# A change to a kernel

A Trainium2 kernel in raw Bass. Each change is traced through the code before it is run; then its result is given, and at the end why.

## The inputs

From the reference program:

~~~python
kernel_name = 'mk_adj_seq_d1_adj_512_87d4fe'
~~~

The reference program's inputs, by name, type and shape:

~~~text
x: float32 [8192, 512]
adj: int32 [8192, 8192]
L0_gnn_W: float32 [512, 64]
L0_gnn_a: float32 [128, 1]
L0_gnn_fc_w: float32 [512, 64]
L0_gnn_fc_b: float32 [512]
L0_gnn_ln1_g: float32 [512]
L0_gnn_ln1_b: float32 [512]
L0_gnn_ln2_g: float32 [512]
L0_gnn_ln2_b: float32 [512]
L0_gnn_fc1_w: float32 [1024, 512]
L0_gnn_fc1_b: float32 [1024]
L0_gnn_fc2_w: float32 [512, 1024]
L0_gnn_fc2_b: float32 [512]
~~~

## The kernel

This version passes the check below. Parts that the changes do not touch are left out, as marked.

~~~python
from contextlib import ExitStack
import numpy as np
import concourse.bass as bass
from concourse import mybir
ALU = mybir.AluOpType
ACT = mybir.ActivationFunctionType
AX_X = mybir.AxisListType.X
F32 = mybir.dt.float32
F32R = mybir.dt.float32r
BF16 = mybir.dt.bfloat16
I32 = mybir.dt.int32
P = 128
N = 8192
D = 512
F = D // 8
FE = F + 2
HID = 2 * D
SLOPE = 0.2
EPS = 1e-5
KT = D // P
HT = HID // P
NT = N // P
BLK = 512
NB = N // BLK
TB = BLK // P
PAIR = 2
NQ = NT // PAIR
RA = 4
RM = 2
RX = 4
SUB = 256
NS = BLK // SUB
TS = SUB // P
GROUP_CHAIN = 2
EPI_CHAIN = 6
MLP_CHAIN = 2
FC1_AT = (0, 0, 1, 2, 4, 6, 7, 9)
GELU_AT = (0, 1, 3, 6, 6, 9, 10, 11)
SPLIT_AT = (2, 4, 4, 7, 10, 11, 12, 13)
FC2_AT = (3, 6, 7, 9, 11, 11, 13, 14)
FC_AT = (5, 8)
X2_AT = (6, 9)
XN_AT = (6, 12)
XT_AT = (9, 12)
HI_AT = (10, 14)
LO_AT = (11, 15)
Y_AT = 15
STORE_AT = 5
LOAD_AT = 6
BIAS_AT = 6
HALF = NQ // NS
WT = NT // 4
WEIGHTS_AT = (0, 1, 3, 5)
STAGE1_AT = 10
BIAS_MM_AT = 13
FC1_PREP_AT = 14
STAGE2_AT = 22
FC2_PREP_AT = 23
ROWS_AT = 29
BIAS3_AT = 31
def gat_layer(nc, x, adj_tiles, w, w_t, a, fc_wt, fc_b, ln1_g, ln1_b, ln2_g, ln2_b,
              fc1_wt, fc1_b, fc2_wt, fc2_b, ident_in, out):
    ctx = ExitStack()
    with ctx:
        def sb(name, shape, dt):
            return ctx.enter_context(nc.sbuf_tensor(name, shape, dt))
        def bank(name):
            return ctx.enter_context(nc.psum_tensor(name, [P, 512], F32))
        def sem(name):
            return ctx.enter_context(nc.semaphore(name))
        def early(names, shape):
            with ExitStack() as own:
                return [own.enter_context(nc.sbuf_tensor(name, shape, F32))[:, :, :] for name in names]
        xin = early([f"xin{i}" for i in range(RX)], [P, TB, D])
        wpos = sb("wpos", [P, NT, 2 * F], F32R)
        wneg = sb("wneg", [P, NT, 2 * F], F32R)
        full = early(["full_pos", "full_neg"], [P, NT, F])
        fc1_hi = sb("fc1_hi", [P, KT, HID], F32R)
        fc1_lo = sb("fc1_lo", [P, KT, HID], F32R)
        fc2_hi = sb("fc2_hi", [P, HT, D], F32R)
        fc2_lo = sb("fc2_lo", [P, HT, D], F32R)
        mpos = sb("mpos", [P, RM, PAIR * BLK], F32R)
        mneg = sb("mneg", [P, RM, PAIR * BLK], F32R)
# ... lines 84 to 93 left out
        mean_wh = sb("mean_wh", [P, 1], F32)
        fc1_bias = sb("fc1_bias", [P, HT], F32)
        stats_2 = sb("stats_2", [P, 2, TB, 6], F32)
        mv_2 = sb("mv_2", [P, 2, TB, 2], F32)
# ... lines 98 to 101 left out
        KIB = 256
        arena = sb("arena", [P, 46 * KIB], F32)
        def part(start, kib):
            return arena[:, start * KIB:(start + kib) * KIB]
        stage = part(28, 16)
        stage1 = stage.rearrange("p (k n) -> p k n", k=KT)
        stage2 = stage.rearrange("p (k n) -> p k n", k=HT)
        ht = part(16, 8).rearrange("p (k n) -> p k n", k=KT)
        w_rows = part(24, 2)[0:F, :]
        wh_all = part(26, 16).rearrange("p (t f) -> p t f", t=NT)
        sact = part(24, 2)[0:NT, 0:3 * P].rearrange("p (c n) -> p c n", c=3)
        adj_ring = part(0, 16).bitcast(I32).rearrange("p (r n) -> p r n", r=RA)
        sign_ring = part(16, 4).bitcast(BF16).rearrange("p (r n) -> p r n", r=RM)
        s_bc = part(20, 4).rearrange("p (r n) -> p r n", r=2)
        a_bc = part(24, 2)
        c_bc = part(26, 2)
        comb = part(28, 2)
        x2 = [part(30 + 4 * i, 4).rearrange("p (t n) -> p t n", t=TS) for i in range(2)]
        xn = part(38, 2)
        tmp = xn
        gl = part(40, 2).rearrange("p (r n) -> p r n", r=2)
        fcb_bc = part(42, 2)
        tail3 = part(40, 1).bitcast(BF16)[0:3, :]
        bias3 = part(44, 1).bitcast(BF16)
        ones3 = part(45, 1).bitcast(BF16)[:, 0:P]
        small = part(42, 4)
        wsb = small[:, 0:KT * FE].rearrange("p (k f) -> p k f", k=KT)
        a2 = sb("a2", [F, 2], F32)
        g1 = sb("g1", [P, KT], F32)
        b1 = sb("b1", [P, KT], F32)
        g2 = sb("g2", [P, KT], F32)
        b2 = sb("b2", [P, KT], F32)
        fc1b = sb("fc1b", [P, HT], F32)
        small = small[:, 5 * NT:].rearrange("p (a n) -> p a n", n=NT)
        sd = small[:, 0:2, :]
        ac = small[:, 2:4, :]
        cols = small[:, 5:9, :]
        bd = small[:, 9:11, :]
        dmax = sb("dmax", [P, 3], F32)
        warm = sb("warm", [P, 2], F32)
        no_nb = sb("no_nb", [P, TB], F32)
        den1 = sb("den1", [P, TB], F32)
        rden = sb("rden", [P, TB], F32)
        sac_dram = nc.dram_tensor("sac_dram", (3, N), F32, kind="Internal").ap()
        banks = [bank(f"bank{i}") for i in range(8)]
        ps_t = banks[0:4]
        ps_wh = banks[4:6]
        ps_wa, ps_misc = banks[6:8]
        ps_dt, ps_dmax, _, ps_s = ps_t
        ps_pos, ps_neg, ps_den, ps_x = banks[0:4]
        ps_f = banks[4:6]
        ps_y = banks[6:8]
        consts_in = sem("consts_in")
        stage1_in = sem("stage1_in")
        stage2_in = sem("stage2_in")
        stage1_read = sem("stage1_read")
        stage2_read = sem("stage2_read")
        hi_copied = sem("hi_copied")
        full_made = sem("full_made")
        rows_in = sem("rows_in")
        carrier = sem("carrier")
        consts_set = sem("consts_set")
        prep_chain = sem("prep_chain")
        bias_mm = sem("bias_mm")
        xin_in = [sem(f"xin_in{i}") for i in range(RX)]
        xin_free = sem("xin_free")
        group_chain = sem("group_chain")
        var1 = sem("var1")
        rstd1 = sem("rstd1")
        xn1 = sem("xn1")
        xt1 = sem("xt1")
        h1 = sem("h1")
        wa_ps = sem("wa_ps")
        wa_sb = sem("wa_sb")
        wh_ps = sem("wh_ps")
        wh_sb = sem("wh_sb")
        dmax_part = sem("dmax_part")
        dmax_row = sem("dmax_row")
# ... lines 180 to 186 left out
        sact_sb = sem("sact_sb")
        sac_out = sem("sac_out")
        mean_ps = sem("mean_ps")
        split_chain = sem("split_chain")
# ... lines 191 to 210 left out
        xb_made = sem("xb_made")
        bias_chain = sem("bias_chain")
        bias3_made = sem("bias3_made")
        den_col = sem("den_col")
# ... lines 215 to 233 left out
        CONSTS = 11
        def has_store(ib, half):
            return not isinstance(ib, int) or 0 <= 2 * ib - 4 + half < 2 * NB - 2
        def blocks(eng, emit):
            emit(0, 0, True, ((False, False), (False, False)))
            emit(1, 1, True, ((False, True), (True, True)))
            with eng.Fori(1, NB // 2) as bi:
                emit(bi * 2, 0, True, ((True, True), (True, True)))
                emit(bi * 2 + 1, 1, True, ((True, True), (True, True)))
            emit(NB, 0, False, ((True, True), (True, True)))
            emit(NB + 1, 1, False, ((True, False), (False, False)))
        @block.sync
        def _(sp):
            xg = x.rearrange("(g t p) n -> g p t n", t=TB, p=P)
            sp.dma_start(xin[0], xg[0]).then_inc(xin_in[0], 16)
            for dst, src in ((ident[:, :], ident_in),
                             (wsb[:, :, 0:F], w.rearrange("(k p) n -> p k n", p=P)), (w_rows, w_t),
                             (a2[:, :], a),
                             (g1[:, :], ln1_g), (b1[:, :], ln1_b), (g2[:, :], ln2_g), (b2[:, :], ln2_b),
                             (fc1b[:, :], fc1_b),
                             (fcw2[0:F, :], fc_wt), (fcw2[F:P, :], fc_wt)):
                sp.dma_start(dst, src).then_inc(consts_in, 16)
# ... lines 256 to 263 left out
            def load_adj(ib, q):
                sp.wait_ge(signed, ib * NQ + (q + 1))
                sp.dma_start(adj_ring[:, q % RA, :],
                             adj_tiles[bass.ds(ib, 1), q].rearrange("b p n -> (b p) n")
                             ).then_inc(adj_in[q % RA], 16)
            for q in range(RA):
                load_adj(0, q)
            sp.wait_ge(sact_sb, 1)
            sp.dma_start(sac_dram[0].rearrange("(t p) -> t p", p=P), sact[:, 0, :]).then_inc(sac_out, 16)
            sp.wait_ge(sac_out, 16)
            sp.dma_start(s_bc[:, 0, :], sac_dram[0:1, 0:BLK].broadcast_to([P, BLK])).then_inc(s_in[0], 16)
            sp.wait_ge(sact_sb, 3)
            for c in range(1, 3):
                sp.dma_start(sac_dram[c].rearrange("(t p) -> t p", p=P), sact[:, c, :]).then_inc(sac_out, 16)
            xs = x.rearrange("(n t p) d -> n p t d", t=TS, p=P)
            os_ = out.rearrange("(n t p) d -> n p t d", t=TS, p=P)
            def block_sp(ib, par, attn, steps):
                first = isinstance(ib, int) and ib == 0
                for q in range(NQ):
                    half, c = divmod(q, HALF)
                    back, front = steps[half]
                    n = 2 * ib - 3 + half
                    if attn and not (first and q < RA):
                        load_adj(ib, q)
                    if first and q == STAGE1_AT:
                        sp.wait_ge(weights_made, NT // WT)
                        sp.wait_ge(mean_ps, 1)
                        sp.dma_start(stage1, fc1_wt.rearrange("(k p) n -> p k n", p=P)).then_inc(stage1_in, 16)
                    if first and q == STAGE2_AT:
                        sp.wait_ge(stage1_read, 1)
                        sp.dma_start(stage2, fc2_wt.rearrange("(k p) n -> p k n", p=P)).then_inc(stage2_in, 16)
                    if first and q == ROWS_AT:
                        sp.wait_ge(stage2_read, 1)
                        sp.dma_start(fcb_bc, fc_b.broadcast_to([P, D])).then_inc(rows_in, 16)
                        sp.dma_start(xn[0:3, :], fc2_b.broadcast_to([3, D])).then_inc(rows_in, 16)
                    if attn and q == 3 * HALF // 4:
                        if first:
                            sp.wait_ge(sac_out, 48)
                        sp.wait_ge(ac_free, ib + 1)
                        for k, dst in ((1, a_bc), (2, c_bc)):
                            sp.dma_start(dst, sac_dram[k:k + 1, bass.ds(ib * BLK, BLK)]
                                         .broadcast_to([P, BLK])).then_inc(ac_in, 16)
                        sp.wait_ge(s_free, ib + 1)
                        nxt = (ib + 1) % NB
                        sp.dma_start(s_bc[:, 1 - par, :], sac_dram[0:1, bass.ds(nxt * BLK, BLK)]
                                     .broadcast_to([P, BLK])).then_inc(s_in[1 - par], 16)
                    odd = half % 2
                    if c == STORE_AT and has_store(ib, half):
                        sp.wait_ge(y_made, n * TS + TS)
                        sp.sem_inc(carrier, 1)
                        sp.dma_start(os_[bass.ds(n - 1, 1)].rearrange("n p t d -> (n p) t d"), x2[odd]
                                     ).then_inc(out_done[odd], 16)
                    if c == LOAD_AT and front:
                        if has_store(ib, half):
                            sp.wait_ge(out_done[odd], (ib - 1) * 16)
                            sp.sem_inc(carrier, 1)
# ... lines 320 to 329 left out
        def _(pool):
            pool.memset(warm[:, :], 0.0).then_inc(consts_set, 1)
            pool.memset(ones[:, :], 1.0).then_inc(consts_set, 1)
            pool.memset(minus_half[:, :], -0.5).then_inc(consts_set, 1)
            pool.wait_ge(consts_set, 4)
            with pool.Fori(0, NB // 2) as gi:
                for par in range(2):
                    pool.wait_ge(var1, gi * 2 + (par + 1))
                    pool.tensor_tensor(rstd_2[:, par, :], var_eps[:, :], minus_half[:, :], ALU.pow
                                       ).then_inc(rstd1, 1)
            pool.wait_ge(wh_sb, 2 * NB + 4)
            pool.wait_ge(exps_set, 2)
            for p in range(NT // WT):
                for c in range(2):
                    tiles = slice(p * WT, (p + 1) * WT)
                    pool.tensor_tensor(full[c][:, tiles, :], wh_all[:, tiles, :],
                                       bd[:, c, tiles].unsqueeze(2).broadcast_to([P, WT, F]), ALU.mult
                                       ).then_inc(full_made, 1)
            pool.wait_ge(prep_chain, 6)
            pool.tensor_tensor(fc1_lo[:, :, :], stage1, fc1_hi[:, :, :].bitcast(F32), ALU.subtract
                               ).then_inc(stage1_read, 1)
            pool.wait_ge(prep_chain, 7)
            pool.tensor_tensor(fc2_lo[:, :, :], stage2, fc2_hi[:, :, :].bitcast(F32), ALU.subtract
                               ).then_inc(stage2_read, 1)
            def block_pool(ib, par, attn, steps):
                for half in range(NS):
                    back, front = steps[half]
                    n = 2 * ib - 3 + half
                    odd = half % 2
                    for c in range(HALF):
                        if front and c == BIAS_AT:
                            if isinstance(ib, int) and ib == 1:
                                pool.wait_ge(rows_in, 32)
                            pool.wait_ge(x_in[odd], ib * 16)
                            for t in range(TS):
                                pool.tensor_tensor(x2[odd][:, t, :], x2[odd][:, t, :], fcb_bc, ALU.add
                                                   ).then_inc(xb_made, 1)
                        for t in range(TS):
                            if front and c == X2_AT[t]:
                                pool.wait_ge(var2, n * TS + (TS + t + 1))
                                pool.tensor_tensor(rstd[:, t:t + 1], var_eps[:, t:t + 1],
                                                   minus_half[:, t:t + 1], ALU.pow).then_inc(rstd2, 1)
                        for h in range(HT):
                            if back and c == SPLIT_AT[h]:
                                pool.wait_ge(mhi_made, n * HT + (h + 1))
                                pool.tensor_tensor(m_lo[:, h % 2, :], gl[:, h % 2, :],
                                                   m_hi[:, h % 2, :].bitcast(F32), ALU.subtract
                                                   ).then_inc(m_made, 1)
            blocks(pool, block_pool)
        @block.scalar
        def _(act):
# ... lines 381 to 387 left out
            def keep(g, par):
                act.wait_ge(wh_ps, g + 1)
                src = ps_wh[par][:, 0:TB * FE].rearrange("p (t c) -> p t c", c=FE)
                act.copy(wh_all[:, bass.ds(g * TB, TB), :], src[:, :, 0:F]).then_inc(wh_sb, 1)
                act.copy(sd[:, :, bass.ds(g * TB, TB)], src[:, :, F:FE].rearrange("p t c -> p c t")
                         ).then_inc(wh_sb, 1)
            def project_act(g, par):
                for k in range(KT):
                    act.wait_ge(xt1, g * KT + (k + 1))
                    act.activation(ht[:, k, :], ps_t[k][:, :], ACT.Identity, bias=b1[:, k:k + 1],
                                   scale=g1[:, k:k + 1]).then_inc(h1, 1)
                    if k == 1 and not (isinstance(g, int) and g == 0):
                        keep(g - 1, 1 - par)
            for g in range(2):
# ... lines 402 to 416 left out
            def high_weights(p):
                tiles = slice(p * WT, (p + 1) * WT)
                for c, wdst in enumerate((wpos, wneg)):
                    act.wait_ge(full_made, 2 * p + c + 1)
                    act.copy(wdst[:, tiles, 0:F], full[c][:, tiles, :]).then_inc(hi_copied, 1)
            def block_act(ib, par, attn, steps):
                act.activation(warm[:, 1:2], warm[:, 0:1], ACT.Gelu)
                for q in range(NQ):
# ... lines 425 to 429 left out
                    if attn:
                        act.wait_ge(signed, ib * NQ + (q + (RA + 1)))
                        act.wait_ge(masks_free, ib * NQ + (q + 1))
                        src = sign_ring[:, q % RM, :]
                        act.activation(mpos[:, q % RM, :], src, ACT.Relu, scale=2.0).then_inc(masks, 1)
                        act.activation(mneg[:, q % RM, :], src, ACT.Relu, scale=-2.0).then_inc(masks, 1)
                    for h in range(HT):
                        if back and c == GELU_AT[h]:
                            act.wait_ge(f_ps, n * HT + (h + 2))
                            act.wait_ge(m_made, n * HT + (h + 1))
                            act.activation(gl[:, h % 2, :], ps_f[h % 2][:, 0:SUB], ACT.Gelu,
                                           bias=fc1_bias[:, h:h + 1]).then_inc(gelu_made, 1)
                    for t in range(TS):
                        if front and c == HI_AT[t]:
                            act.wait_ge(xt2, n * TS + (TS + t + 2))
                            if t == 0:
                                act.wait_ge(f_ps, n * HT + (HT + 1))
                            act.copy(h2_hi[:, :, t * P:(t + 1) * P],
                                     ps_x[:, :].rearrange("p (k n) -> p k n", k=KT)).then_inc(h2hi_made, 1)
            blocks(act, block_act)
        @block.vector
        def _(dve):
# ... lines 452 to 460 left out
            def group_stats(g, turn, par):
                base = g * GROUP_CHAIN
                dve.wait_ge(xin_in[par], turn * 16 + 16)
                for t in range(TB):
                    ins = dve.bn_stats(stats_2[:, par % 2, t, :], xin[par][:, t, :])
                ins.then_inc(group_chain, 1)
                dve.wait_ge(group_chain, base + 1)
                dve.sem_inc(carrier, 1)
                for t in range(TB):
                    ins = dve.bn_aggr(mv_2[:, par % 2, t, :], stats_2[:, par % 2, t, :])
                ins.then_inc(group_chain, 1)
                dve.wait_ge(group_chain, base + 2)
                dve.wait_ge(rstd1, g + 1)
                dve.tensor_scalar(var_eps[:, :], mv_2[:, par % 2, :, 1], EPS, None, ALU.add).then_inc(var1, 1)
            def group_rows(g, par):
                dve.wait_ge(rstd1, g + 2)
                for t in range(TB):
                    ins = dve.tensor_scalar(xin[par][:, t, :], xin[par][:, t, :], mv_2[:, par % 2, t, 0:1],
                                            rstd_2[:, par % 2, t:t + 1], ALU.subtract, ALU.mult)
                ins.then_inc(xn1, 1)
            group_stats(0, 0, 0)
            with dve.Fori(0, NB // RX - 1) as gi:
# ... lines 483 to 491 left out
            dve.tensor_reduce(dmax[:, 0:1], sd[:, 1, :], AX_X, ALU.max).then_inc(dmax_part, 1)
            dve.tensor_scalar(negd[:, :], sd[:, 1, :], -1.0, None, ALU.mult).then_inc(split_chain, 1)
            dve.memset(ps_den[:, :], 0.0).then_inc(split_chain, 1)
            dve.wait_ge(dmax_row, 1)
# ... lines 496 to 498 left out
            dve.wait_ge(dmax_all, 1)
            dve.tensor_scalar(cols[:, 0, :], sd[:, 1, :], dmax[:, 2:3], None, ALU.subtract).then_inc(cols_set, 1)
            dve.tensor_scalar(cols[:, 1, :], sd[:, 0, :], dmax[:, 2:3], 0.0, ALU.add, ALU.min).then_inc(cols_set, 1)
            dve.tensor_scalar(cols[:, 2, :], sd[:, 0, :], dmax[:, 2:3], 0.0, ALU.add, ALU.max).then_inc(cols_set, 1)
            dve.wait_ge(exps_set, 4)
            step = 2
            for i in range(3):
# ... lines 506 to 510 left out
                if i < 2:
                    for c, ddst in enumerate((den_pos, den_neg)):
                        src = bd[:, c, :] if i == 0 else cols[:, c, :]
                        dve.tensor_tensor(cols[:, c, :], src, ddst[:, :, i], ALU.subtract).then_inc(split_chain, 1)
                    step += 2
                    dve.wait_ge(split_chain, step)
            def low_weights(p):
                tiles = slice(p * WT, (p + 1) * WT)
                for c, wdst in enumerate((wpos, wneg)):
                    dve.wait_ge(hi_copied, 2 * p + c + 1)
                    dve.tensor_tensor(wdst[:, tiles, F:2 * F], full[c][:, tiles, :],
                                      wdst[:, tiles, 0:F].bitcast(F32), ALU.subtract).then_inc(low_made, 1)
                dve.wait_ge(low_made, 2 * p + 2)
                dve.sem_inc(weights_made, 1)
                if p == NT // WT - 1:
                    dve.wait_ge(mean_ps, 1)
                    dve.tensor_scalar(mean_wh[0:F, :], ps_wh[0][0:F, 0:1], 1.0 / N, None, ALU.mult
                                      ).then_inc(split_chain, 1)
                    dve.wait_ge(split_chain, step + 1)
            def prepare(q):
                if q == FC1_PREP_AT:
                    dve.wait_ge(bias_mm, 1)
                    dve.tensor_tensor(fc1_bias[:, :], ps_y[0][:, 0:HT], fc1b[:, :], ALU.add).then_inc(prep_chain, 1)
                    for k in range(KT):
                        dve.tensor_scalar(stage1[:, k, :], stage1[:, k, :], g2[:, k:k + 1], None, ALU.mult
                                          ).then_inc(prep_chain, 1)
                if q == FC1_PREP_AT + 2:
                    dve.wait_ge(prep_chain, 5)
                    dve.tensor_copy(fc1_hi[:, :, :], stage1).then_inc(prep_chain, 1)
                if q == FC2_PREP_AT:
                    dve.wait_ge(stage2_in, 16)
                    dve.tensor_copy(fc2_hi[:, :, :], stage2).then_inc(prep_chain, 1)
                if q == BIAS3_AT:
                    dve.wait_ge(rows_in, 32)
                    dve.memset(ones3, 1.0).then_inc(bias_chain, 1)
                    for p3 in range(3):
                        dve.tensor_copy(tail3, xn[0:3, :]).then_inc(bias_chain, 1)
                        dve.wait_ge(bias_chain, 1 + 3 * p3 + 1)
                        if p3 == 0:
                            dve.tensor_scalar(bias3[0:3, :], tail3, ident[0:3, 0:1], None, ALU.mult
                                              ).then_inc(bias_chain, 1)
                        else:
                            dve.scalar_tensor_tensor(out=bias3[0:3, :], in0=tail3, scalar=ident[0:3, p3:p3 + 1],
                                                     in1=bias3[0:3, :], op0=ALU.mult, op1=ALU.add
                                                     ).then_inc(bias_chain, 1)
                        dve.tensor_tensor(xn[0:3, :], xn[0:3, :], tail3, ALU.subtract).then_inc(bias_chain, 1)
                        dve.wait_ge(bias_chain, 1 + 3 * p3 + 3)
                    dve.sem_inc(bias3_made, 1)
            def s_loads(ib, par):
                if isinstance(ib, int):
                    return (ib // 2 + 1) * 16
                return (ib - par) * 8 + 16
            def sign(ib, par, q):
                dve.wait_ge(masks, ib * (2 * NQ) + (2 * q + 2))
                for u in range(PAIR):
                    j = PAIR * q + u
                    ins = dve.tensor_scalar(sign_ring[:, q % RM, u * BLK:(u + 1) * BLK], s_bc[:, par, :],
                                            negd[:, j:j + 1], 0.5, ALU.is_ge, ALU.subtract)
                ins.then_inc(sign_made, 1)
                if q == NQ - 1:
                    dve.wait_ge(sign_made, ib * NQ + NQ)
                    dve.sem_inc(s_free, 1)
            def mask_sign(ib, q):
                k = ib * NQ + q
                dve.wait_ge(sign_made, k + 1)
                dve.wait_ge(adj_in[q % RA], ib * (16 * NQ // RA) + 16 * (q // RA + 1))
                dve.scalar_tensor_tensor(out=sign_ring[:, q % RM, :], in0=adj_ring[:, q % RA, :], scalar=0.0,
                                         in1=sign_ring[:, q % RM, :], op0=ALU.is_gt, op1=ALU.mult
                                         ).then_inc(signed, 1)
            def epilogue(ib, q):
                e = ib * EPI_CHAIN
                if q == 0:
                    dve.wait_ge(attn_ps, ib + 1)
                    dve.wait_ge(ac_in, ib * 32 + 32)
                    dve.wait_ge(comb_free, ib + 1)
                    dve.tensor_tensor(comb, a_bc, ps_pos[:, :], ALU.mult).then_inc(epi_chain, 1)
                    dve.tensor_tensor(tmp, c_bc, ps_neg[:, :], ALU.mult).then_inc(epi_chain, 1)
                    dve.wait_ge(epi_chain, e + 1)
                    h = P // 2
                    dve.tensor_tensor(a_bc[0:h, :], a_bc[0:h, :], ps_den[0:h, :], ALU.mult).then_inc(den_parts, 1)
                    dve.tensor_tensor(a_bc[h:P, :], c_bc[h:P, :], ps_den[h:P, :], ALU.mult).then_inc(den_parts, 1)
                if q == 1:
                    dve.wait_ge(den_parts, ib * 2 + 2)
                    dve.sem_inc(attn_ps_free, 1)
                    dve.wait_ge(epi_chain, e + 2)
                    dve.tensor_tensor(comb, comb, tmp, ALU.add).then_inc(epi_chain, 1)
                if q == 3:
                    dve.wait_ge(den_col, ib + 1)
                    dve.tensor_scalar(no_nb[:, :], ps_x[:, 0:TB], 0.0, None, ALU.is_equal).then_inc(epi_chain, 1)
                    dve.wait_ge(epi_chain, e + 4)
                    dve.tensor_tensor(den1[:, :], no_nb[:, :], ps_x[:, 0:TB], ALU.add).then_inc(epi_chain, 1)
                    dve.wait_ge(epi_chain, e + 5)
                    dve.sem_inc(den_col_read, 1)
                    dve.reciprocal(rden[:, :], den1[:, :]).then_inc(epi_chain, 1)
                if q == 5:
                    dve.wait_ge(den_sum, ib + 1)
                    dve.tensor_scalar(c_bc, ps_x[:, :], 0.0, None, ALU.is_equal).then_inc(den_read, 1)
                    dve.wait_ge(den_read, ib + 1)
                    dve.wait_ge(epi_chain, e + 6)
                    dve.scalar_tensor_tensor(out=comb, in0=c_bc, scalar=mean_wh[:, 0:1], in1=comb,
                                             op0=ALU.mult, op1=ALU.add).then_inc(comb_made, 1)
                    dve.wait_ge(comb_made, ib + 1)
                    dve.sem_inc(ac_free, 1)
            def rows_and_stats(n, half, t):
# ... lines 615 to 618 left out
                dve.scalar_tensor_tensor(out=slot, in0=ps_x[:, :], scalar=rden[:, tile:tile + 1], in1=slot,
                                         op0=ALU.mult, op1=ALU.add).then_inc(x2_made, 1)
                dve.wait_ge(x2_made, n * TS + (t + 1))
                dve.bn_stats(stats[:, t, :], slot).then_inc(mlp_chain, 1)
# ... lines 623 to 625 left out
                dve.wait_ge(mlp_chain, c + 2)
                dve.tensor_scalar(var_eps[:, t:t + 1], mv[:, t, 1:2], EPS, None, ALU.add).then_inc(var2, 1)
            def normalise(n, half, t):
                dve.wait_ge(rstd2, n * TS + (t + 1))
                dve.wait_ge(xt2, n * TS + (t + 1))
                dve.tensor_scalar(xn, x2[half][:, t, :], mv[:, t, 0:1], rstd[:, t:t + 1],
                                  ALU.subtract, ALU.mult).then_inc(xn2, 1)
            def low_half(n, t):
                dve.wait_ge(h2hi_made, n * TS + (t + 1))
                cut = slice(t * P, (t + 1) * P)
                dve.tensor_tensor(h2_lo[:, :, cut], ps_x[:, :].rearrange("p (k n) -> p k n", k=KT),
                                  h2_hi[:, :, cut].bitcast(F32), ALU.subtract).then_inc(h2_made, 1)
            def gelu_high(n, h):
                dve.wait_ge(gelu_made, n * HT + (h + 3))
                dve.wait_ge(m_free, n * HT + (h + 1))
                dve.tensor_copy(m_hi[:, h % 2, :], gl[:, h % 2, :]).then_inc(mhi_made, 1)
            def finish_rows(n, half):
                dve.wait_ge(y_ps, n + 1)
                for t in range(TS):
                    slot = x2[1 - half][:, t, :]
                    dve.tensor_tensor(slot, ps_y[t][:, :], slot, ALU.add).then_inc(y_made, 1)
            def block_dve(ib, par, attn, steps):
                if attn:
                    dve.wait_ge(s_in[par], s_loads(ib, par))
# ... lines 650 to 678 left out
        def _(pe):
# ... lines 680 to 685 left out
            def transpose_group(g, par, k):
                if k == 0:
                    pe.wait_ge(xn1, g + 1)
                for t in range(TB):
                    ins = pe.transpose(ps_t[k][:, t * P:(t + 1) * P], xin[par][:, t, k * P:(k + 1) * P],
                                       ident[:, :])
                ins.then_inc(xt1, 1)
                if k == KT - 1:
                    pe.wait_ge(xt1, g * KT + KT)
                    pe.sem_inc(xin_free, 1)
            def project(g, par):
                pe.wait_ge(wh_sb, g * 2 + 2)
                for k in range(KT):
                    pe.wait_ge(h1, g * KT + (k + 1))
                    for t in range(TB):
                        ins = pe.matmul(ps_wh[par % 2][:, t * FE:(t + 1) * FE], ht[:, k, t * P:(t + 1) * P],
                                        wsb[:, k, :], start=(k == 0 and t == 0),
                                        stop=(k == KT - 1 and t == TB - 1))
                    if k == KT - 1:
                        ins.then_inc(wh_ps, 1)
                    if not (isinstance(g, int) and g == NB - 1):
                        transpose_group(g + 1, (par + 1) % RX, k)
            for k in range(KT):
                ins = pe.matmul(ps_wa[:, 2 * k:2 * k + 2], w_rows[:, k * P:(k + 1) * P], a2[:, :],
                                start=True, stop=True)
            ins.then_inc(wa_ps, 1)
            for k in range(KT):
                transpose_group(0, 0, k)
# ... lines 714 to 726 left out
            for t in range(NT):
                ins = pe.matmul(ps_wh[0][0:F, 0:1], wh_all[:, t, :], ones[:, 0:1], start=(t == 0), stop=(t == NT - 1))
            ins.then_inc(mean_ps, 1)
            pe.wait_ge(exps_set, 4)
            for c in range(2):
                ins = pe.transpose(ps_misc[0:NT, c * P:(c + 1) * P], ac[:, c, :], ident[:, :])
            ins.then_inc(ac_ps, 1)
            def attention(ib, q):
                pe.wait_ge(masks, ib * (2 * NQ) + (2 * q + 6))
                if isinstance(ib, int) and ib == 0 and q % (WT // PAIR) == 0:
                    pe.wait_ge(weights_made, q // (WT // PAIR) + 1)
# ... lines 738 to 745 left out
                for c, (m, dw) in enumerate(((mpos, den_pos), (mneg, den_neg))):
                    for u in range(PAIR):
# ... lines 748 to 750 left out
                        ins = pe.matmul(ps_den[o:o + 3, :], dw[:, j, :], half, start=(q == 0), stop=(q == NQ - 1),
                                        tile_position=(0, o))
                ins.then_inc(masks_free, 1)
                if q == NQ - 1:
                    pe.wait_ge(masks_free, ib * NQ + (NQ + RM))
                    pe.sem_inc(attn_ps, 1)
            def denominators(ib, q):
                if q == 1:
                    pe.wait_ge(den_parts, ib * 2 + 2)
                    for t in range(TB):
                        ins = pe.matmul(ps_x[:, t:t + 1], a_bc[:, t * P:(t + 1) * P], ones[:, 0:1],
                                        start=True, stop=True)
                    ins.then_inc(den_col, 1)
                if q == 3:
                    pe.wait_ge(den_col_read, ib + 1)
                    pe.matmul(ps_x[:, :], ones[:, :], a_bc, start=True, stop=True).then_inc(den_sum, 1)
            def fc(ib, n, half, t):
                pe.wait_ge(comb_made, ib + 1)
                if t > 0:
                    pe.wait_ge(x2_made, n * TS + t)
                c = (half * TS + t) * P
                pe.matmul(ps_x[:, :], comb[:, c:c + P], fcw2[:, :], start=True, stop=True).then_inc(fc_ps, 1)
                if half == NS - 1 and t == TS - 1:
                    pe.wait_ge(fc_ps, n * TS + TS)
                    pe.sem_inc(comb_free, 1)
            def transpose_rows(n, t):
                pe.wait_ge(xn2, n * TS + (t + 1))
                if t == 0:
                    pe.wait_ge(x2_made, n * TS + TS)
                pe.wait_ge(h2_made, n * TS + (t + 1))
                for k in range(KT):
                    ins = pe.transpose(ps_x[:, k * P:(k + 1) * P], xn[:, k * P:(k + 1) * P], ident[:, :])
                ins.then_inc(xt2, 1)
            def fc1(n, h):
                if h == 0:
                    pe.wait_ge(h2_made, n * TS + (TS + 1))
                pe.wait_ge(gelu_made, n * HT + (h + 1))
                cut = slice(h * P, (h + 1) * P)
                i = 0
                for wt, v in ((fc1_hi, h2_hi), (fc1_lo, h2_hi), (fc1_hi, h2_lo)):
                    for k in range(KT):
                        ins = pe.matmul(ps_f[h % 2][:, 0:SUB], wt[:, k, cut], v[:, k, :],
                                        start=(i == 0), stop=(i == 3 * KT - 1))
                        i += 1
                ins.then_inc(f_ps, 1)
            def fc2(ib, n, h):
                if h == 0:
                    pe.wait_ge(y_made, n * TS + TS)
                    if isinstance(ib, int) and ib == 1:
                        pe.wait_ge(bias3_made, 1)
                    for t in range(TS):
                        pe.matmul(ps_y[t][:, :], ones3[0:3, :], bias3[0:3, :], start=True, stop=False)
                pe.wait_ge(m_made, n * HT + (h + 3))
                for t in range(TS):
                    cut = slice(t * P, (t + 1) * P)
                    for i, (m, wt) in enumerate(((m_hi, fc2_hi), (m_hi, fc2_lo), (m_lo, fc2_hi))):
                        ins = pe.matmul(ps_y[t][:, :], m[:, h % 2, cut], wt[:, h, :],
                                        start=False, stop=(h == HT - 1 and i == 2))
                ins.then_inc(m_free, 1)
                if h == HT - 1:
                    pe.wait_ge(m_free, n * HT + (HT + 2))
                    pe.sem_inc(y_ps, 1)
            def block_pe(ib, par, attn, steps):
                for q in range(NQ):
                    half, c = divmod(q, HALF)
                    back, front = steps[half]
                    n = 2 * ib - 3 + half
                    for h in range(HT):
                        if back and c == FC2_AT[h]:
                            fc2(ib, n, h)
                        if back and c == FC1_AT[h]:
                            fc1(n, h)
                    if isinstance(ib, int) and ib == 0 and q == BIAS_MM_AT:
                        pe.wait_ge(stage1_in, 16)
                        for h in range(HT):
                            for k in range(KT):
                                ins = pe.matmul(ps_y[0][:, h:h + 1], stage1[:, k, h * P:(h + 1) * P],
                                                b2[:, k:k + 1], start=(k == 0), stop=(k == KT - 1))
                        ins.then_inc(bias_mm, 1)
                    if steps[0][1]:
                        denominators(ib - 1, q)
                    for t in range(TS):
                        if front and c == XT_AT[t]:
                            transpose_rows(n + 1, t)
                        if front and c == FC_AT[t]:
                            fc(ib - 1, n + 1, half, t)
                    if attn:
                        attention(ib, q)
            blocks(pe, block_pe)
def kernel(**inputs):
    import concourse.bacc as bacc
    from concourse.bass_utils import run_bass_kernel_spmd
    nc = bacc.Bacc("TRN2", target_bir_lowering=False, num_devices=1)
    g = {k.replace("L0_gnn_", ""): np.asarray(v) for k, v in inputs.items()}
    adj = g["adj"].reshape(NB, BLK, NQ, PAIR, P).transpose(0, 2, 4, 3, 1).reshape(NB, NQ, P, PAIR * BLK)
    def columns(v):
        return v.reshape(-1, P).T
    arrays = {
        "x": g["x"], "adj_tiles": adj, "w": g["W"], "w_t": g["W"].T, "a": g["a"].reshape(2, F).T,
        "fc_wt": g["fc_w"].T, "fc_b": g["fc_b"].reshape(1, D),
        "ln1_g": columns(g["ln1_g"]), "ln1_b": columns(g["ln1_b"]),
        "ln2_g": columns(g["ln2_g"]), "ln2_b": columns(g["ln2_b"]),
        "fc1_wt": g["fc1_w"].T, "fc1_b": columns(g["fc1_b"]),
        "fc2_wt": g["fc2_w"].T, "fc2_b": g["fc2_b"].reshape(1, D),
        "ident_in": np.eye(P, dtype=np.float32),
    }
    arrays = {k: np.ascontiguousarray(v) for k, v in arrays.items()}
    aps = {k: nc.dram_tensor("in_" + k, v.shape, mybir.dt.from_np(v.dtype), kind="ExternalInput").ap()
           for k, v in arrays.items()}
    out = nc.dram_tensor("out", (N, D), F32, kind="ExternalOutput").ap()
# ... lines 861 to 864 left out
~~~

## The check

Each version is built for the chip and then run in the instruction-level simulator with its race detector on. The run must end, and the outputs must be finite and agree with the reference within bounds. A version can fail by a data race, a semaphore race, a deadlock, NaN or inf, wrong values, a read of memory that it has not written, or a refusal by the build. The simulator fills memory that was never written with NaN and refuses most reads of bytes that still belong to an earlier tile.

## Change 1, to the kernel above

~~~diff
--- before.py
+++ after.py
@@ -52,12 +52,13 @@
 WT = NT // 4
 WEIGHTS_AT = (0, 1, 3, 5)
 STAGE1_AT = 10
-BIAS_MM_AT = 13
-FC1_PREP_AT = 14
-STAGE2_AT = 22
-FC2_PREP_AT = 23
-ROWS_AT = 29
-BIAS3_AT = 31
+FC1_PREP_AT = 10
+BIAS_MM_AT = 10
+ROW3_AT = 14
+BIAS3_AT = 16
+STAGE2_AT = 21
+FC2_PREP_AT = 22
+FCB_AT = 30
 def gat_layer(nc, x, adj_tiles, w, w_t, a, fc_wt, fc_b, ln1_g, ln1_b, ln2_g, ln2_b,
               fc1_wt, fc1_b, fc2_wt, fc2_b, ident_in, out):
     ctx = ExitStack()
@@ -121,7 +122,8 @@
         tmp = xn
         gl = part(40, 2).rearrange("p (r n) -> p r n", r=2)
         fcb_bc = part(42, 2)
-        tail3 = part(40, 1).bitcast(BF16)[0:3, :]
+        row3 = c_bc[0:3, :]
+        tail3 = part(24, 1).bitcast(BF16)[0:3, :]
         bias3 = part(44, 1).bitcast(BF16)
         ones3 = part(45, 1).bitcast(BF16)[:, 0:P]
         small = part(42, 4)
@@ -158,7 +160,8 @@
         stage2_read = sem("stage2_read")
         hi_copied = sem("hi_copied")
         full_made = sem("full_made")
-        rows_in = sem("rows_in")
+        row3_in = sem("row3_in")
+        fcb_in = sem("fcb_in")
         carrier = sem("carrier")
         consts_set = sem("consts_set")
         prep_chain = sem("prep_chain")
@@ -291,14 +294,17 @@
                         sp.dma_start(stage1, fc1_wt.rearrange("(k p) n -> p k n", p=P)).then_inc(stage1_in, 16)
                     if first and q == STAGE2_AT:
                         sp.wait_ge(stage1_read, 1)
+                        sp.wait_ge(bias_mm, 1)
                         sp.dma_start(stage2, fc2_wt.rearrange("(k p) n -> p k n", p=P)).then_inc(stage2_in, 16)
-                    if first and q == ROWS_AT:
-                        sp.wait_ge(stage2_read, 1)
-                        sp.dma_start(fcb_bc, fc_b.broadcast_to([P, D])).then_inc(rows_in, 16)
-                        sp.dma_start(xn[0:3, :], fc2_b.broadcast_to([3, D])).then_inc(rows_in, 16)
+                    if first and q == ROW3_AT:
+                        sp.wait_ge(sac_out, 48)
+                        sp.dma_start(row3, fc2_b.broadcast_to([3, D])).then_inc(row3_in, 16)
+                    if first and q == FCB_AT:
+                        sp.wait_ge(stage2_read, 2)
+                        sp.dma_start(fcb_bc, fc_b.broadcast_to([P, D])).then_inc(fcb_in, 16)
                     if attn and q == 3 * HALF // 4:
                         if first:
-                            sp.wait_ge(sac_out, 48)
+                            sp.wait_ge(bias3_made, 1)
                         sp.wait_ge(ac_free, ib + 1)
                         for k, dst in ((1, a_bc), (2, c_bc)):
                             sp.dma_start(dst, sac_dram[k:k + 1, bass.ds(ib * BLK, BLK)]
@@ -345,12 +351,14 @@
                     pool.tensor_tensor(full[c][:, tiles, :], wh_all[:, tiles, :],
                                        bd[:, c, tiles].unsqueeze(2).broadcast_to([P, WT, F]), ALU.mult
                                        ).then_inc(full_made, 1)
-            pool.wait_ge(prep_chain, 6)
-            pool.tensor_tensor(fc1_lo[:, :, :], stage1, fc1_hi[:, :, :].bitcast(F32), ALU.subtract
-                               ).then_inc(stage1_read, 1)
-            pool.wait_ge(prep_chain, 7)
-            pool.tensor_tensor(fc2_lo[:, :, :], stage2, fc2_hi[:, :, :].bitcast(F32), ALU.subtract
-                               ).then_inc(stage2_read, 1)
+            for k in range(KT):
+                pool.wait_ge(prep_chain, k + 1)
+                ins = pool.scalar_tensor_tensor(out=fc1_lo[:, k, :], in0=stage1[:, k, :], scalar=g2[:, k:k + 1],
+                                                in1=fc1_hi[:, k, :].bitcast(F32), op0=ALU.mult, op1=ALU.subtract)
+            ins.then_inc(stage1_read, 1)
+            pool.wait_ge(prep_chain, KT + 1)
+            pool.tensor_tensor(fc2_lo[:, 0:HT // 2, :], stage2[:, 0:HT // 2, :],
+                               fc2_hi[:, 0:HT // 2, :].bitcast(F32), ALU.subtract).then_inc(stage2_read, 1)
             def block_pool(ib, par, attn, steps):
                 for half in range(NS):
                     back, front = steps[half]
@@ -359,7 +367,7 @@
                     for c in range(HALF):
                         if front and c == BIAS_AT:
                             if isinstance(ib, int) and ib == 1:
-                                pool.wait_ge(rows_in, 32)
+                                pool.wait_ge(fcb_in, 16)
                             pool.wait_ge(x_in[odd], ib * 16)
                             for t in range(TS):
                                 pool.tensor_tensor(x2[odd][:, t, :], x2[odd][:, t, :], fcb_bc, ALU.add
@@ -529,22 +537,26 @@
                     dve.wait_ge(split_chain, step + 1)
             def prepare(q):
                 if q == FC1_PREP_AT:
+                    dve.wait_ge(stage1_in, 16)
+                    for k in range(KT):
+                        dve.tensor_scalar(fc1_hi[:, k, :], stage1[:, k, :], g2[:, k:k + 1], None, ALU.mult
+                                          ).then_inc(prep_chain, 1)
+                if q == FC2_PREP_AT:
                     dve.wait_ge(bias_mm, 1)
-                    dve.tensor_tensor(fc1_bias[:, :], ps_y[0][:, 0:HT], fc1b[:, :], ALU.add).then_inc(prep_chain, 1)
-                    for k in range(KT):
-                        dve.tensor_scalar(stage1[:, k, :], stage1[:, k, :], g2[:, k:k + 1], None, ALU.mult
-                                          ).then_inc(prep_chain, 1)
-                if q == FC1_PREP_AT + 2:
-                    dve.wait_ge(prep_chain, 5)
-                    dve.tensor_copy(fc1_hi[:, :, :], stage1).then_inc(prep_chain, 1)
-                if q == FC2_PREP_AT:
+                    dve.tensor_tensor(fc1_bias[:, :], ps_y[0][:, 0:HT], fc1b[:, :], ALU.add).then_inc(bias_chain, 1)
                     dve.wait_ge(stage2_in, 16)
-                    dve.tensor_copy(fc2_hi[:, :, :], stage2).then_inc(prep_chain, 1)
+                    for i in range(2):
+                        part_h = slice(i * HT // 2, (i + 1) * HT // 2)
+                        dve.tensor_copy(fc2_hi[:, part_h, :], stage2[:, part_h, :]).then_inc(prep_chain, 1)
+                if q == FC2_PREP_AT + 2:
+                    dve.wait_ge(prep_chain, KT + 2)
+                    dve.tensor_tensor(fc2_lo[:, HT // 2:, :], stage2[:, HT // 2:, :],
+                                      fc2_hi[:, HT // 2:, :].bitcast(F32), ALU.subtract).then_inc(stage2_read, 1)
                 if q == BIAS3_AT:
-                    dve.wait_ge(rows_in, 32)
+                    dve.wait_ge(row3_in, 16)
                     dve.memset(ones3, 1.0).then_inc(bias_chain, 1)
                     for p3 in range(3):
-                        dve.tensor_copy(tail3, xn[0:3, :]).then_inc(bias_chain, 1)
+                        dve.tensor_copy(tail3, row3).then_inc(bias_chain, 1)
                         dve.wait_ge(bias_chain, 1 + 3 * p3 + 1)
                         if p3 == 0:
                             dve.tensor_scalar(bias3[0:3, :], tail3, ident[0:3, 0:1], None, ALU.mult
@@ -553,7 +565,7 @@
                             dve.scalar_tensor_tensor(out=bias3[0:3, :], in0=tail3, scalar=ident[0:3, p3:p3 + 1],
                                                      in1=bias3[0:3, :], op0=ALU.mult, op1=ALU.add
                                                      ).then_inc(bias_chain, 1)
-                        dve.tensor_tensor(xn[0:3, :], xn[0:3, :], tail3, ALU.subtract).then_inc(bias_chain, 1)
+                        dve.tensor_tensor(row3, row3, tail3, ALU.subtract).then_inc(bias_chain, 1)
                         dve.wait_ge(bias_chain, 1 + 3 * p3 + 3)
                     dve.sem_inc(bias3_made, 1)
             def s_loads(ib, par):
@@ -820,13 +832,14 @@
                             fc2(ib, n, h)
                         if back and c == FC1_AT[h]:
                             fc1(n, h)
-                    if isinstance(ib, int) and ib == 0 and q == BIAS_MM_AT:
+                    if isinstance(ib, int) and ib == 0 and BIAS_MM_AT <= q < BIAS_MM_AT + HT:
+                        h = q - BIAS_MM_AT
                         pe.wait_ge(stage1_in, 16)
-                        for h in range(HT):
-                            for k in range(KT):
-                                ins = pe.matmul(ps_y[0][:, h:h + 1], stage1[:, k, h * P:(h + 1) * P],
-                                                b2[:, k:k + 1], start=(k == 0), stop=(k == KT - 1))
-                        ins.then_inc(bias_mm, 1)
+                        for k in range(KT):
+                            ins = pe.matmul(ps_y[0][:, h:h + 1], stage1[:, k, h * P:(h + 1) * P],
+                                            b2[:, k:k + 1], start=(k == 0), stop=(k == KT - 1))
+                        if h == HT - 1:
+                            ins.then_inc(bias_mm, 1)
                     if steps[0][1]:
                         denominators(ib - 1, q)
                     for t in range(TS):
~~~

### Trace

1. The diff, hunk by hunk.
   - Constants: FC1_PREP_AT and BIAS_MM_AT become 10. ROW3_AT=14, BIAS3_AT=16, STAGE2_AT=21, FC2_PREP_AT=22 and FCB_AT=30; ROWS_AT goes.
   - Arena: `row3 = c_bc[0:3, :]` (KiB 26-28), `tail3` moves to KiB 24.
   - Semaphores: `rows_in` splits into `row3_in` and `fcb_in`.
   - Sync: stage2 load also waits `bias_mm`; row3 load after `sac_out` 48; fcb load after `stage2_read` 2; the a/c load in the first block waits `bias3_made` instead of `sac_out` 48.
   - Pool: `fc1_lo` made in KT fused steps; half of `fc2_lo`; `fcb_in` 16.
   - Vector: `fc1_hi` from scaled stage1; `fc1_bias` at FC2_PREP_AT on `bias_chain`; `fc2_hi` in halves; second half of `fc2_lo`; bias3 from `row3`.
   - PE: bias matmuls spread over q=10..17, one h per q.

2. Numbers. NT=64, NQ=32, NS=2, HALF=16, KT=4, HT=8, WT=16, so NT//WT=4. `3 * HALF // 4` is 12, and it is compared with `q`, not with `c`.

3. New prep on stage1. Sync at q=10 waits `weights_made` 4 and `mean_ps` 1, then loads KiB 28-44. Vector waits `stage1_in` 16 and writes `fc1_hi[:, k, :]` with `prep_chain` 1..4. Pool waits k+1, reads stage1, g2 and `fc1_hi`, and writes `fc1_lo`. All are SBUF, start partition 0 and F32-sized; the Pool engine touches no PSUM. stage1 is no longer rewritten in place, so the PE reads of stage1 with b2 meet only other readers. Does the unscaled stage1 still give the right bias? The old matmul also ran before the scaling, since the scaling waited for `bias_mm`; the product is unchanged. That settles it.

4. Values of `fc1_lo`: stage1*g2 - fc1_hi equals the earlier difference, up to whether the product is rounded first. `fc1_hi` now receives the scaled product directly in F32R. Numerically equivalent at this precision.

5. PE bias matmuls: h = q-10, from 0 at q=10 to 7 at q=17, each group of KT=4 finished before the next starts, all in bank6 columns 0..7. The Trainium skill says that `first_mm` clears bits and not data over the bank, so closed columns keep their sums. `bias_mm` rises on h=7, at q=17. Vector reads it at q=22 after waiting. Fine in order.

6. stage2 load at q=21: waits `stage1_read` 1 (Pool's last k, which itself needs prep_chain 4) and `bias_mm` 1. That covers the Vector, Pool and PE readers of stage1. `prep_chain` reaches 4, then 5 and 6 for the two fc2 halves; Pool waits KT+1=5 and Vector KT+2=6. `stage2_read` gets one from each engine, matching the wait for 2.

7. Old bytes under row3 and tail3. KiB 26-28 is the start of `wh_all`; its readers are Pool's full products (behind `weights_made` 4) and the PE mean (behind `mean_ps`), both waited by sync at q=10. KiB 24 holds `sact`, read by the `sac_dram` stores; row3's load waits `sac_out` 48, that is three stores of 16. Vector follows through `row3_in` 16. bias3 at KiB 44 covers the tail of `ac` and part of `cols`; `ac` was transposed before `sact` could be completed, and `cols` is read in the setup of the den weights. Memory order here holds.

8. Then a_bc and c_bc must not be loaded over tail3 and row3 before bias3 is done. The change orders this with, at q=12 in block 0,
   `if first: sp.wait_ge(bias3_made, 1)`.
   Who raises `bias3_made`? Only `dve.sem_inc(bias3_made, 1)` at the end of `prepare(BIAS3_AT)`. That branch starts with `dve.wait_ge(row3_in, 16)`. `row3_in` is raised only by
   `sp.dma_start(row3, fc2_b.broadcast_to([3, D])).then_inc(row3_in, 16)`,
   under `q == ROW3_AT`, which is 14.

9. The sync stream of block 0, walked by hand.
   - q=0..3: no adj load, as the ring is prefilled.
   - q=4..9: load_adj.
   - q=10: load_adj(10), then the stage1 load.
   - q=11: load_adj(11), possibly other traffic.
   - q=12: load_adj(12), then the wait for `bias3_made` ≥ 1.
   - q=14: row3 load, not reached until q=12 passes.

   Could the row3 load be emitted ahead of the wait? Both sit in one Python loop over q on the same engine, so the sequencer meets q=12 first and blocks. Could an earlier block supply the count? Block 0 is the first, and its `first` flag is the only path to the row3 load. The prologue prints no row3 DMA. The omitted sync lines 256-263 and 320-329 precede the new names and are not touched by the diff, so they cannot mention `row3_in`; an increment of `bias3_made` there is not printed.

10. What the other engines do. With sync stopped after load_adj(12), Vector has adj tiles 0..12; `mask_sign(0, 13)` waits `adj_in[1]` at 16*(13//4+1)=64, while only tiles 1, 5 and 9 gave 48. Even if Vector got past that, `prepare(16)` waits for `row3_in`. Hence Vector waits for sync and sync for Vector. Activation and PE starve on signs and masks behind it. The order of calls inside block_dve is left out, but no order there produces `row3_in`.

11. Anything met before q=12? The work reached by then is the stage1 load, `fc1_hi`, Pool's `fc1_lo` and the first bias matmuls; steps 3 and 5 found those ordered. The later places, `fc1_bias` on `bias_chain` (count 11 after memset and nine steps, so waits 2..10 are not met early) and `fcb_in`, are never reached. For the build, the new Pool `scalar_tensor_tensor` uses a [P,1] scalar and SBUF operands; nothing printed makes it illegal.

12. Weighing. The cycle sync(q=12) → `bias3_made` → Vector → `row3_in` → sync(q=14) holds on every schedule, and no race or bad value precedes it in the printed code. The forecast is a hang in the first block.

Verdict before the run: it deadlocks (chance of passing: 3 in 100).

### Result

The version was refused by the build.

~~~text
ValueError: I-988: Engine Pool is invalid for TensorScalarPtr instruction. Must be DVE. A scalar_tensor_tensor runs only on the Vector engine (DVE), and the compiler refuses the program. Use nc.vector.scalar_tensor_tensor
  line 874, in kernel: gat_layer(nc, out=out, **aps)
  line 335, in gat_layer: @block.gpsimd
  line 356, in _: ins = pool.scalar_tensor_tensor(out=fc1_lo[:, k, :], in0=stage1[:, k, :], scalar=g2[:, k:k + 1],
~~~

## Trying a fix

The build says that TensorScalarPtr is invalid on engine Pool and names line 356, `ins = pool.scalar_tensor_tensor(out=fc1_lo[:, k, :], ...)`, inside `@block.gpsimd`. Change 1 put this fused multiply and subtract there in place of a plain `pool.tensor_tensor`; step 11 of the trace passed it as legal. A repair has to form `stage1*g2 - fc1_hi` on the Vector engine, wait for the four `fc1_hi` writes, and still raise `stage1_read` once. Pool could only do it in two dependent passes, so the fused form moves. Steps 8 to 10 also found a second fault behind the refusal: sync waits for `bias3_made` at q=12, before the row3 load at q=14. That wait and its loads must come later in block 0, after Vector's `prepare(16)` can finish.

~~~diff
--- before.py
+++ after.py
@@ -59,4 +59,5 @@
 STAGE2_AT = 21
 FC2_PREP_AT = 22
+AC_AT = 20
 FCB_AT = 30
 def gat_layer(nc, x, adj_tiles, w, w_t, a, fc_wt, fc_b, ln1_g, ln1_b, ln2_g, ln2_b,
@@ -303,5 +304,5 @@
                         sp.wait_ge(stage2_read, 2)
                         sp.dma_start(fcb_bc, fc_b.broadcast_to([P, D])).then_inc(fcb_in, 16)
-                    if attn and q == 3 * HALF // 4:
+                    if attn and q == (AC_AT if first else 3 * HALF // 4):
                         if first:
                             sp.wait_ge(bias3_made, 1)
@@ -352,9 +353,4 @@
                                        bd[:, c, tiles].unsqueeze(2).broadcast_to([P, WT, F]), ALU.mult
                                        ).then_inc(full_made, 1)
-            for k in range(KT):
-                pool.wait_ge(prep_chain, k + 1)
-                ins = pool.scalar_tensor_tensor(out=fc1_lo[:, k, :], in0=stage1[:, k, :], scalar=g2[:, k:k + 1],
-                                                in1=fc1_hi[:, k, :].bitcast(F32), op0=ALU.mult, op1=ALU.subtract)
-            ins.then_inc(stage1_read, 1)
             pool.wait_ge(prep_chain, KT + 1)
             pool.tensor_tensor(fc2_lo[:, 0:HT // 2, :], stage2[:, 0:HT // 2, :],
@@ -542,4 +538,11 @@
                         dve.tensor_scalar(fc1_hi[:, k, :], stage1[:, k, :], g2[:, k:k + 1], None, ALU.mult
                                           ).then_inc(prep_chain, 1)
+                if q == FC1_PREP_AT + 2:
+                    dve.wait_ge(prep_chain, KT)
+                    for k in range(KT):
+                        ins = dve.scalar_tensor_tensor(out=fc1_lo[:, k, :], in0=stage1[:, k, :],
+                                                       scalar=g2[:, k:k + 1], in1=fc1_hi[:, k, :].bitcast(F32),
+                                                       op0=ALU.mult, op1=ALU.subtract)
+                    ins.then_inc(stage1_read, 1)
                 if q == FC2_PREP_AT:
                     dve.wait_ge(bias_mm, 1)
~~~

The fused operation now sits on the engine that the message demands, at q=12, after `prep_chain` 4, and `stage1_read` still reaches 1 before sync needs it at q=21. Sync issues row3 at q=14 and waits for `bias3_made` only at q=20, with adjacency tiles through 20 already issued, so the cycle opens. The `s_bc` load still precedes block 1. The remaining risk is the left-out body of `block_dve` and the earlier reuse of arena bytes by `bias3`. Chance of passing: 80 in 100.

The patched version passed the check.

The run confirms that the refusal and the deadlock of steps 8 to 10 are gone; the patched version was not run on a chip. It cures the fault for the check, giving up Pool's share of `fc1_lo` and its overlap with Vector. No run tested the `AC_AT` hunk alone. The cause's "must come later in block 0" is too strong: moving the row3 load and `prepare` earlier could also break the cycle, and "only" two passes on Pool is unshown. That a repair "has to" use the Vector engine is too strong as well: plain operations that Pool accepts, in separate passes, were not ruled out.

## Why change 1 failed

An instruction has to exist on the engine whose queue issues it; for this one the rule comes from the build's message. Before the change, Vector scaled `stage1` in place, so Pool needed only a plain `tensor_tensor` subtract. The second fault has its own rule: a queue runs in order, so a wait may not depend on a load issued later in that queue. Before, this place waited for `sac_out` 48, raised by earlier stores.

On a chip. The build refuses this version, so no program exists and nothing reaches a chip.

The trace in hindsight. Step 11 went wrong. It said of the new Pool `scalar_tensor_tensor` that "nothing printed makes it illegal", having looked at the memory and shape of the operands. Step 3 likewise checked SBUF, start partition and PSUM access. Neither asked whether the operation exists on Pool. The printed code gave a strong hint: every other `scalar_tensor_tensor` is issued by `dve`, as in `mask_sign` and `epilogue`, while the printed Pool compute is `memset` and `tensor_tensor` only. A hint is not the rule, which the message states.

The deadlock of steps 8 to 10 follows from the printed code, provided that no left-out line raises `bias3_made`, but no run showed it, since the build refused first. The recount of `adj_in[1]`, 48 against 64, is right. The patched version does not have that cycle: in block 0 sync issues the row3 load at q=14 and meets the wait at `AC_AT`, 20. Step 12 weighed only the run-time hang, since step 11 had found no fault for the build, so its verdict named the wrong failure.

To carry over. When a change puts a new kind of instruction on an engine's queue, check that the instruction is allowed on that engine before tracing semaphores: the build accepts `scalar_tensor_tensor` only on the Vector engine, while the `tensor_tensor` calls that this kernel issues on Pool pass there.
